# A change to a kernel

A Trainium2 kernel in raw Bass for eight cores. Each change is traced through the code before it is run; then its result is given, and at the end why.

## The inputs

From the reference program:

~~~python
kernel_name = 'mk_seq_postln_d1_jaxref_1024_330853'
def setup_inputs(seed: int = 0):
    np.random.seed(seed)
    _w = jnp.asarray
    def _L0_attn_setup():
        import jax, jax.numpy as jnp
        import numpy as np
        B, N, D_MODEL, H = (4, 2048, 1024, 16)
        key = jax.random.key(seed)
        k1, k2, k3 = jax.random.split(key, 3)
        x = jax.random.normal(k1, (B, N, D_MODEL), dtype=jnp.float32)
        Wqkv = jax.random.normal(k2, (3 * D_MODEL, D_MODEL), dtype=jnp.float32) * 0.02
        bqkv = jnp.zeros((3 * D_MODEL,), dtype=jnp.float32)
        Wo = jax.random.normal(k3, (D_MODEL, D_MODEL), dtype=jnp.float32) * 0.02
        bo = jnp.zeros((D_MODEL,), dtype=jnp.float32)
        return {'x': x, 'Wqkv': Wqkv, 'bqkv': bqkv, 'Wo': Wo, 'bo': bo}
    _L0_attn_in = _L0_attn_setup()
    def _L0_ffn_setup():
        import jax, jax.numpy as jnp
        import numpy as np
        H = 1024
        DFF = 4096
        E_ROUTED = 7
        TOP_K = 2
        def _swiglu(flat, gate_w, up_w, down_w):
            g = flat @ gate_w.T
            up = flat @ up_w.T
            return jax.nn.silu(g) * up @ down_w.T
        key = jax.random.key(seed)
        ks = jax.random.split(key, 8)
        s = 0.02
        return {'x': jax.random.normal(ks[0], (4, 2048, H), jnp.float32), 'shared_up': jax.random.normal(ks[1], (DFF, H), jnp.float32) * s, 'shared_gate': jax.random.normal(ks[2], (DFF, H), jnp.float32) * s, 'shared_down': jax.random.normal(ks[3], (H, DFF), jnp.float32) * s, 'routed_up': jax.random.normal(ks[4], (E_ROUTED, DFF, H), jnp.float32) * s, 'routed_gate': jax.random.normal(ks[5], (E_ROUTED, DFF, H), jnp.float32) * s, 'routed_down': jax.random.normal(ks[6], (E_ROUTED, H, DFF), jnp.float32) * s, 'router_w': jax.random.normal(ks[7], (E_ROUTED, H), jnp.float32) * 0.02}
    _L0_ffn_in = _L0_ffn_setup()
    _d = {
        "L0_attn_x": _L0_attn_in["x"],
        "L0_attn_Wqkv": _L0_attn_in["Wqkv"],
        "L0_attn_bqkv": _L0_attn_in["bqkv"],
        "L0_attn_Wo": _L0_attn_in["Wo"],
        "L0_attn_bo": _L0_attn_in["bo"],
        "L0_ffn_shared_up": _L0_ffn_in["shared_up"],
        "L0_ffn_shared_gate": _L0_ffn_in["shared_gate"],
        "L0_ffn_shared_down": _L0_ffn_in["shared_down"],
        "L0_ffn_routed_up": _L0_ffn_in["routed_up"],
        "L0_ffn_routed_gate": _L0_ffn_in["routed_gate"],
        "L0_ffn_routed_down": _L0_ffn_in["routed_down"],
        "L0_ffn_router_w": _L0_ffn_in["router_w"],
    }
    _x0 = _d["L0_attn_x"]
    _d["L0_attn_x"] = jax.random.normal(jax.random.fold_in(jax.random.key(seed), 1), (4, 4096, 1024), dtype=_x0.dtype)
    del _x0
    return _d
~~~

## The kernel

This version passes the check below. Parts that the changes do not touch are left out, as marked.

~~~python
import numpy as np
import concourse.bass as bass
import concourse.mybir as mybir
from concourse.bass_utils import run_bass_kernel_spmd
F32 = mybir.dt.float32
BF16 = mybir.dt.bfloat16
I32 = mybir.dt.int32
AF = mybir.ActivationFunctionType
ALU = mybir.AluOpType
AX = mybir.AxisListType
B, N, D = 4, 4096, 1024
DFF, NEXP = 4096, 7
TOK = 2048
KC = 8
PAIRS = 8
KT = 32
QCN, QW = 4, 512
NT = 16
FQN = 8
TCN = 4
TILES = (2 * TOK + NEXP * 255) // 256
NCH = 16
CHF = 256
# ... lines 24 to 32 stand in the diff
    bk_c = nc.dram_tensor("bk_c", [128, 8], F32, kind="ExternalInput").ap()
    bo_row = nc.dram_tensor("bo_row", [1, D], F32, kind="ExternalInput").ap()
    bv_row = nc.dram_tensor("bv_row", [1, D], F32, kind="ExternalInput").ap()
    ident32 = nc.dram_tensor("ident32", [128, 128], F32, kind="ExternalInput").ap()
    upper = nc.dram_tensor("upper", [128, 128], F32, kind="ExternalInput").ap()
    grid = nc.dram_tensor("grid", [128, 80], F32, kind="ExternalInput").ap()
    sgt = nc.dram_tensor("sgt", [128, KC, DFF], F32, kind="ExternalInput").ap()
    sut = nc.dram_tensor("sut", [128, KC, DFF], F32, kind="ExternalInput").ap()
    sdt = nc.dram_tensor("sdt", [128, 32, D], F32, kind="ExternalInput").ap()
# ... lines 42 to 66 stand in the diff
    bst = al("bst", [128, 2, 12], F32)
    mv = al("mv", [128, NT, 2], F32)
    lnv = al("lnv", [128, NT], F32)
    rstd = al("rstd", [128, NT], F32)
# ... lines 71 to 76 left out
    adr_i = al("adr_i", [128, 2, NT], I32)
    list_s = al("list_s", [128, BLK], I32)
    widx = al("widx", [128, TILES * NCH], I32)
    esm = al("esm", [128, 4, 8], F32)
# ... lines 81 to 87 stand in the diff
    xgT = al("xgT", [128, 2, KC, 256], BF16)
    s1r = al("s1r", [128, 2, 2, 256], BF16)
    hr = al("hr", [128, 2, 2, 256], BF16)
    y0 = nc.sbuf_base
    ystage = al("ystage", [128, 2, 2, D], F32)
# ... lines 93 to 110 left out
    acc = al("acc", [128, NT, D], F32)
# ... lines 112 to 114 left out
    wo_s = al("wo_s", [128, KC, D], BF16)
    b0 = nc.sbuf_base
    wg, wu, wd = [], [], []
    for i in range(2):
        wg.append(al(f"wg{i}", [128, KC, 512], BF16))
        wu.append(al(f"wu{i}", [128, KC, 512], BF16))
        wd.append(al(f"wd{i}", [128, 4, D], BF16))
    x1T = al("x1T", [128, KC, TOK], BF16)
    a_end = nc.sbuf_base
    assert a_end - a0 == RING * 2 * ROW and a_end <= nc.sbuf_top, (a_end, nc.sbuf_top)
    nc.sbuf_base = a0
    ring = [al(f"ring{i}", [128, ROW], BF16) for i in range(RING)]
    nc.sbuf_base = a0
# ... lines 128 to 169 stand in the diff
    bn_set, ln_set = sem("bn_set"), sem("ln_set")
    x1b_set, xt_done, x1T_set, lg_done = (
        sem("x1b_set"), sem("xt_done"), sem("x1T_set"), sem("lg_done"))
    rt_step, prb_set, rank_done, sort_step = sem("rt_step"), sem("prb_set"), sem("rank_done"), sem("sort_step")
    zero_set, list_out, list_in = sem("zero_set"), sem("list_out"), sem("list_in")
    wg_in, wu_in, wd_in = ([sem(f"{n}{i}") for i in range(2)] for n in ("wg_in", "wu_in", "wd_in"))
    g_done, u_done, silu_set, h_set = sem("g_done"), sem("u_done"), sem("silu_set"), sem("h_set")
    o_done, o_added = sem("o_done"), sem("o_added")
    ring_in = [sem(f"ring_in{i}") for i in range(RING)]
    xg_in, ck_done = sem("xg_in"), sem("ck_done")
    yt_done, yv_set, ya_set = sem("yt_done"), sem("yv_set"), sem("ya_set")
    y_out = [sem("y_out0"), sem("y_out1")]
    yg_in = [sem(f"yg_in{i}") for i in range(3)]
# ... lines 183 to 280 stand in the diff
                    t.wait_ge(z_set, 2 * (i - 1))
                for half in range(2):
                    for kc in range(KC):
                        mm = t.matmul(pb[2 * (i % 2) + half][:], attnT[:, kc, i * 128:(i + 1) * 128],
                                      wo_s[:, kc, half * 512:(half + 1) * 512],
                                      start=(kc == 0), stop=(kc == KC - 1))
                    mm.then_inc(y_done, 1)
            if 2 <= i < NT + 2:
# ... lines 289 to 292 left out
                for kc in range(KC):
                    mm = t.transpose(pbh[4 + j % 2][:, kc * 128:(kc + 1) * 128],
                                     x1b[:, j % 2, kc * 128:(kc + 1) * 128], idbf[:])
                mm.then_inc(xt_done, 1)
            if i >= 3:
                j = i - 3
                t.wait_ge(x1T_set, j + 1)
                for kc in range(KC):
                    mm = t.matmul(pb[6][:, j * 8:j * 8 + 7], x1T[:, kc, j * 128:(j + 1) * 128], rw_s[:, kc, 0:7],
                                  start=(kc == 0), stop=(kc == KC - 1))
                mm.then_inc(lg_done, 1)
        def shared_down(u):
# ... lines 305 to 307 left out
            for o in range(8):
                ts, half = o // 2, o % 2
# ... lines 310 to 313 left out
                for fsub in range(4):
                    mm = t.matmul(pb[4 + o % 4][:], hbuf[:, u % 2, fsub, ts * 128:(ts + 1) * 128],
                                  wd[par][:, fsub, half * 512:(half + 1) * 512],
                                  start=(fsub == 0), stop=(fsub == 3))
                mm.then_inc(o_done, 1)
        for u in range(SH_UNITS):
# ... lines 320 to 325 left out
            for fsub in range(4):
# ... lines 327 to 329 left out
                for kc in range(KC):
                    mm = t.matmul(pb[i % 2][:], wg[par][:, kc, fsub * 128:(fsub + 1) * 128],
                                  x1T[:, kc, tc * 512:(tc + 1) * 512], start=(kc == 0), stop=(kc == KC - 1))
                mm.then_inc(g_done, 1)
                for kc in range(KC):
                    mm = t.matmul(pb[2 + i % 2][:], wu[par][:, kc, fsub * 128:(fsub + 1) * 128],
                                  x1T[:, kc, tc * 512:(tc + 1) * 512], start=(kc == 0), stop=(kc == KC - 1))
                mm.then_inc(u_done, 1)
# ... lines 338 to 345 left out
        def gathered_transpose(tl):
# ... lines 347 to 349 left out
            for sub in range(2):
                for kc in range(KC):
                    mm = t.transpose(pbh[2 * sub + s % 2][:, kc * 128:(kc + 1) * 128],
                                     xg[:, sub, kc * 128:(kc + 1) * 128], idbf[:])
                mm.then_inc(g_done if sub == 0 else u_done, 1)
        def routed_down(k):
# ... lines 356 to 363 left out
            for fb in range(2):
                for sub in range(2):
                    for half in range(2):
                        mm = t.matmul(pb[4 + 2 * sub + half][:], hr[:, k % 2, fb, sub * 128:(sub + 1) * 128],
                                      ring[k % RING][:, 2 * KC * CHF + fb * D + half * 512:2 * KC * CHF + fb * D + half * 512 + 512],
                                      start=(c == 0 and fb == 0), stop=(c == NCH - 1 and fb == 1))
                        if c == NCH - 1 and fb == 1 and half == 1:
                            mm.then_inc(yt_done if sub == 0 else ck_done, 1)
            if c < NCH - 1:
                mm.then_inc(ck_done, 1)
        gathered_transpose(0)
        for k in range(NCK):
# ... lines 376 to 379 left out
            t.wait_ge(ring_in[k % RING], 16 * (k // RING + 1))
# ... lines 381 to 383 left out
            for part in range(2):
                for fb in range(2):
                    for kc in range(KC):
                        w0 = (part * KC + kc) * CHF + fb * 128
                        mm = t.matmul(pb[2 * part + s % 2][:, fb * 256:(fb + 1) * 256],
                                      ring[k % RING][:, w0:w0 + 128], xgT[:, tl % 2, kc, :],
                                      start=(kc == 0), stop=(kc == KC - 1))
                mm.then_inc(g_done if part == 0 else u_done, 1)
            if k > 0:
                routed_down(k - 1)
# ... lines 394 to 454 stand in the diff
                            op0=ALU.subtract, op1=ALU.mult).then_inc(x1_set, 1)
        def evict_x1T(j):
            v.wait_ge(xt_done, j + 1)
            v.tensor_copy(out=x1T[:, :, j * 128:(j + 1) * 128],
                          in_=pbh[4 + j % 2][:].rearrange("p (a b) -> p a b", a=KC)).then_inc(x1T_set, 1)
        for i in range(NT + 3):
            if i < NT:
                v.wait_ge(res_set, i + 1)
                for half in range(2):
                    v.wait_ge(y_done, 2 * i + half + 1)
                    v.tensor_tensor(out=acc[:, i, half * 512:(half + 1) * 512],
                                    in0=acc[:, i, half * 512:(half + 1) * 512],
                                    in1=pb[2 * (i % 2) + half][:], op=ALU.add).then_inc(z_set, 1)
# ... lines 468 to 471 left out
                v.bn_stats(out=bst[:, i % 2, 6:12], in_=acc[:, i, 512:1024]).then_inc(bn_set, 1)
# ... lines 473 to 489 left out
        v.reduce_max(out=vec(0), in_=L, axis=AX.X).then_inc(rt_step, 1)
# ... lines 491 to 493 left out
        v.reduce_sum(out=vec(1), in_=P, axis=AX.X).then_inc(rt_step, 1)
        v.wait_ge(rt_step, 4)
        v.reciprocal(out=vec(2), in_=vec(1)).then_inc(rt_step, 1)
        v.wait_ge(rt_step, 5)
        v.tensor_tensor(out=P, in0=P, in1=vecb(2), op=ALU.mult).then_inc(rt_step, 1)
        v.wait_ge(rt_step, 6)
        v.reduce_max(out=vec(3), in_=P, axis=AX.X).then_inc(rt_step, 1)
# ... lines 501 to 503 left out
        v.scalar_tensor_tensor(out=T1, in0=T1, scalar=-64.0, in1=iota64, op0=ALU.mult, op1=ALU.add).then_inc(sort_step, 1)
        v.wait_ge(sort_step, 2)
        v.tensor_reduce(out=vec(4), in_=T1, axis=AX.X, op=ALU.min).then_inc(sort_step, 1)
# ... lines 507 to 509 left out
        v.scalar_tensor_tensor(out=T2, in0=O1, scalar=-2.0, in1=P, op0=ALU.mult, op1=ALU.add).then_inc(rt_step, 1)
        v.wait_ge(rt_step, 9)
        v.reduce_max(out=vec(5), in_=T2, axis=AX.X).then_inc(rt_step, 1)
# ... lines 513 to 515 left out
        v.scalar_tensor_tensor(out=T1, in0=T1, scalar=-64.0, in1=iota64, op0=ALU.mult, op1=ALU.add).then_inc(sort_step, 1)
        v.wait_ge(sort_step, 5)
        v.tensor_reduce(out=vec(6), in_=T1, axis=AX.X, op=ALU.min).then_inc(sort_step, 1)
# ... lines 519 to 523 left out
        v.tensor_tensor(out=mbf[:].rearrange("p (a b) -> p a b", b=8)[:, :, 0:7], in0=O1, in1=O2,
                        op=ALU.add).then_inc(rt_step, 1)
# ... lines 526 to 528 left out
        v.reciprocal(out=vec(8), in_=vec(7)).then_inc(sort_step, 1)
# ... lines 530 to 589 left out
        def shared_add(u):
            tc = u % TCN
            for o in range(8):
                ts, half = o // 2, o % 2
# ... lines 594 to 598 left out
                dst = acc[:, tc * 4 + ts, half * 512:(half + 1) * 512]
                v.tensor_tensor(out=dst, in0=dst, in1=pb[4 + o % 4][:], op=ALU.add).then_inc(o_added, 1)
        for u in range(SH_UNITS):
            for fsub in range(4):
# ... lines 603 to 607 left out
                v.tensor_tensor(out=hbuf[:, u % 2, fsub, :], in0=s1b[:, fsub, :], in1=pb[2 + i % 2][:],
                                op=ALU.mult).then_inc(h_set, 1)
# ... lines 610 to 614 left out
        def evict_gathered(tl):
            s = gather_step(tl)
            v.wait_ge(g_done, s + 1)
            if tl >= 2:
                v.wait_ge(u_done, chunk_step((tl - 1) * NCH - 1) + 1)
# ... lines 620 to 623 left out
        def evict_tile(tl):
# ... lines 625 to 629 left out
            for half in range(2):
                v.tensor_copy(out=ystage[:, tl % 2, 0, half * 512:(half + 1) * 512],
                              in_=pb[4 + half][:]).then_inc(yv_set, 1)
        evict_gathered(0)
        for k in range(NCK):
# ... lines 635 to 642 left out
            v.tensor_tensor(out=hr[:, k % 2].rearrange("p a b -> p (a b)"),
                            in0=s1r[:, k % 2].rearrange("p a b -> p (a b)"), in1=pb[2 + s % 2][:],
                            op=ALU.mult).then_inc(h_set, 1)
# ... lines 646 to 648 left out
        def finish(i):
# ... lines 650 to 652 left out
            v.tensor_scalar(out=outb[:, i % 3, :], in0=acc[:, i, :], scalar1=mv[:, i, 0:1], scalar2=rstd[:, i:i + 1],
                            op0=ALU.subtract, op1=ALU.mult).then_inc(fo_set, 1)
        for i in range(NT):
            v.wait_ge(yg_in[i % 3], 32 * (i // 3 + 1))
            v.scalar_tensor_tensor(out=acc[:, i, :], in0=yg[:, i % 3, 0, :], scalar=vecs[:, 9, i:i + 1],
                                   in1=acc[:, i, :], op0=ALU.mult, op1=ALU.add).then_inc(f_set, 1)
            v.wait_ge(f_set, 2 * i + 1)
            v.scalar_tensor_tensor(out=acc[:, i, :], in0=yg[:, i % 3, 1, :], scalar=vecs[:, 10, i:i + 1],
                                   in1=acc[:, i, :], op0=ALU.mult, op1=ALU.add).then_inc(f_set, 1)
# ... lines 662 to 664 left out
            v.bn_stats(out=bst[:, i % 2, 0:6], in_=acc[:, i, 0:512])
            v.bn_stats(out=bst[:, i % 2, 6:12], in_=acc[:, i, 512:1024]).then_inc(fbn_set, 1)
            v.wait_ge(fbn_set, i + 1)
            v.bn_aggr(out=mv[:, i, :], in_=bst[:, i % 2, :]).then_inc(fst_set, 1)
            if i >= 1:
# ... lines 670 to 707 stand in the diff
                s.activation(out=lnv[:, i:i + 1], in_=mv[:, i, 1:2], func=AF.Ln, bias=eps_s[:]).then_inc(ln_set, 1)
                s.wait_ge(ln_set, i + 1)
                s.activation(out=rstd[:, i:i + 1], in_=lnv[:, i:i + 1], func=AF.Exp, scale=-0.5).then_inc(rstd_set, 1)
            if i >= 1:
# ... lines 712 to 716 left out
                s.copy(out=x1b[:, j % 2, :], in_=acc[:, j, :]).then_inc(x1b_set, 1)
        s.wait_ge(rt_step, 3)
        s.activation(out=prb[:, :, 0:7], in_=lgt[:, :, 0:7], func=AF.Exp).then_inc(prb_set, 1)
        for i in range(SH_STEPS):
# ... lines 721 to 723 left out
            s.activation(out=s1b[:, i % 4, :], in_=pb[i % 2][:], func=AF.Silu).then_inc(silu_set, 1)
        def evict_tile(tl):
            s.wait_ge(ck_done, (tl + 1) * NCH)
# ... lines 727 to 730 left out
            for half in range(2):
                s.copy(out=ystage[:, tl % 2, 1, half * 512:(half + 1) * 512],
                       in_=pb[6 + half][:]).then_inc(ya_set, 1)
        for k in range(NCK):
            tl, c = k // NCH, k % NCH
# ... lines 736 to 739 left out
            s.activation(out=s1r[:, k % 2].rearrange("p a b -> p (a b)"), in_=pb[st % 2][:],
# ... lines 741 to 744 left out
        for i in range(NT):
            s.wait_ge(fst_set, i + 1)
            s.activation(out=lnv[:, i:i + 1], in_=mv[:, i, 1:2], func=AF.Ln, bias=eps_s[:]).then_inc(fln_set, 1)
# ... lines 748 to 775 stand in the diff
            if fq >= 2:
                g.wait_ge(g_done, (fq - 1) * TCN * 4)
            g.dma_start(out=wg[par][:], in_=sgt[:, :, fs]).then_inc(wg_in[par], 16)
            if fq >= 2:
                g.wait_ge(u_done, (fq - 1) * TCN * 4)
            g.dma_start(out=wu[par][:], in_=sut[:, :, fs]).then_inc(wu_in[par], 16)
# ... lines 782 to 787 stand in the diff
                g.wait_ge(list_out, 16)
                g.wait_ge(rt_step, 25)
                for k in range(2):
                    for i in range(NT):
                        g.indirect_dma_start(out=slot_d, out_offset=bass.IndirectOffsetOnAxis(adr_i[:, k, i:i + 1], 0),
# ... lines 793 to 798 left out
        def gather_tokens(tl):
# ... lines 800 to 802 left out
                g.wait_ge(u_done, gather_step(tl - 1) + 1)
            for sub in range(2):
                g.indirect_dma_start(out=xg[:, sub, :], out_offset=None, in_=x1d,
# ... lines 806 to 811 stand in the diff
                g.wait_ge(o_done, (FQN - 1) * TCN * 8)
            elif k < RING:
# ... lines 814 to 820 stand in the diff
        for i in range(2):
            g.wait_ge(y_out[i], 32 * len(range(i, TILES, 2)))
        for i in range(NT):
            if i >= 3:
                g.wait_ge(f_set, 2 * (i - 2))
            for k in range(2):
# ... lines 827 to 862 stand in the diff
        for tl in range(TILES):
            y.wait_ge(yv_set, 2 * (tl + 1))
            y.dma_start(out=ybuf[tl * 256:tl * 256 + 128, :], in_=ystage[:, tl % 2, 0, :]).then_inc(y_out[tl % 2], 16)
# ... lines 866 to 879 left out
def _pack_inputs(L0_attn_x, L0_attn_Wqkv, L0_attn_bqkv, L0_attn_Wo, L0_attn_bo,
# ... lines 881 to 893 left out
    wqkv_t = np.empty((128, PAIRS, 3, KC, 128), f32)
# ... lines 895 to 898 left out
    bk = bqkv[k_rows]
# ... lines 900 to 902 left out
    bo_row = np.ascontiguousarray(bo.reshape(1, D))
    bv_row = np.ascontiguousarray(bv.reshape(1, D))
# ... lines 905 to 909 left out
    wtab = np.empty((NEXP, NCH, 128, ROW), f32)
    half = KC * CHF
    for part, w in enumerate((L0_ffn_routed_gate, L0_ffn_routed_up)):
# ... lines 913 to 916 left out
    wtab = wtab.reshape(NEXP * NCH * 128, ROW)
# ... lines 918 to 920 left out
    p = np.arange(128)[:, None]
    grid[:, 0:8] = np.arange(8)
    grid[:, 8:16] = np.arange(8) + 64
    grid[:, 16:24] = np.arange(8) * 256
    grid[:, 24:24 + TILES] = np.arange(TILES)
    grid[:, 46:46 + NCH] = np.arange(NCH) * 128 + p
    grid[:, 62:62 + NT] = np.arange(NT) * 128 + p
    shared = dict(wqkv_t=wqkv_t, wo_t=wo_t, bq_c=bq_c, bk_c=bk_c, bo_row=bo_row,
                  bv_row=bv_row, ident32=np.eye(128, dtype=f32),
                  upper=np.triu(np.ones((128, 128), f32), 1), grid=grid,
                  sgt=sgt, sut=sut, sdt=sdt, wtab=wtab, rw_t=rw_t)
    in_maps = []
# ... lines 933 to 943 stand in the diff
    nc = build_nc()
    res = run_bass_kernel_spmd(nc, in_maps, core_ids=list(range(8)))
    full = np.empty((B, N, D), np.float32)
    for c in range(8):
        full[c // 2, (c % 2) * TOK:(c % 2 + 1) * TOK] = res.results[c]["out"]
    return full
~~~

## The check

Each version is built for the chip and then run in the instruction-level simulator with its race detector on. The run must end, and the outputs must be finite and agree with the reference within bounds. A version can fail by a data race, a semaphore race, a deadlock, NaN or inf, wrong values, a read of memory that it has not written, or a refusal by the build. The simulator fills memory that was never written with NaN and refuses most reads of bytes that still belong to an earlier tile.

## Change 1, to the kernel above

~~~diff
--- before.py
+++ after.py
@@ -24,9 +24,28 @@
 ROW = 3 * KC * CHF
 RING = 8
 BLK = 2 * TILES
+ITER = PAIRS * QCN * KT
+ESN = 4
+CONVN = 4
+CONV_A = 14
+MAIN = [(kind, c) for c in range(8) for kind in (("V", "K", "Q") if c < 4 else ("V", "K"))]
+KQ = [m for m in MAIN if m[0] != "V"]
+GROUPS = []
+for m in MAIN:
+    GROUPS.append(m)
+    if m in KQ[2:]:
+        GROUPS.append(("B", KQ.index(m) - 2))
+GROUPS += [("B", 10), ("B", 11)]
+NG = len(GROUPS)
+PARTS = [(j, part) for j in range(NG) for part in range(1 if GROUPS[j][0] == "B" else 4)]
+def parts_before(i):
+    qc, kt = i // KT, i % KT
+    per = len(PARTS) // QCN
+    return per * qc + (min(per, 5 + (kt - 2) * (per - 5) // 22) if kt >= 2 else 0)
 def build_nc():
     nc = bass.Bass("TRN2", target_bir_lowering=False)
-    xkv = nc.dram_tensor("xkv", [N, D], F32, kind="ExternalInput").ap()
+    xt_in = nc.dram_tensor("xt_in", [128, 8, KC, 512], F32, kind="ExternalInput").ap()
+    xq = nc.dram_tensor("xq", [TOK, D], F32, kind="ExternalInput").ap()
     wqkv_t = nc.dram_tensor("wqkv_t", [128, PAIRS, 3, KC, 128], F32, kind="ExternalInput").ap()
     wo_t = nc.dram_tensor("wo_t", [128, KC * D], F32, kind="ExternalInput").ap()
     bq_c = nc.dram_tensor("bq_c", [128, 8], F32, kind="ExternalInput").ap()
@@ -42,25 +61,21 @@
     wtab = nc.dram_tensor("wtab", [NEXP * NCH * 128, ROW], F32, kind="ExternalInput").ap()
     rw_t = nc.dram_tensor("rw_t", [128, KC, 7], F32, kind="ExternalInput").ap()
     out = nc.dram_tensor("out", [TOK, D], F32, kind="ExternalOutput").ap()
-    rscr = nc.dram_tensor("rscr", [8, QW], F32, kind="Internal").ap()
+    wbf = nc.dram_tensor("wbf", [NEXP * NCH * 128, ROW], BF16, kind="Internal").ap()
     x1d = nc.dram_tensor("x1d", [TOK, D], BF16, kind="Internal").ap()
     slot_d = nc.dram_tensor("slot_d", [128 * BLK, 1], I32, kind="Internal").ap()
     ybuf = nc.dram_tensor("ybuf", [TILES * 256, D], F32, kind="Internal").ap()
     al = nc.alloc_sbuf_tensor
-    id32 = al("id32", [128, 128], F32)
     idbf = al("idbf", [128, 128], BF16)
     bq_s = al("bq_s", [128, 8], F32)
     bk_s = al("bk_s", [128, 8], F32)
-    ones_c = al("ones_c", [128, 1], BF16)
-    ones_r = al("ones_r", [1, 128], BF16)
     ones_m = al("ones_m", [128, 128], BF16)
     ones_f = al("ones_f", [128, 16], F32)
     upp_s = al("upp_s", [128, 128], BF16)
     grid_s = al("grid_s", [128, 80], F32)
     rw_s = al("rw_s", [128, KC, 8], BF16)
-    nm_s = al("nm_s", [128, 1], F32)
-    nm_r = al("nm_r", [1, 1], F32)
-    mh_s = al("mh_s", [1, 16], F32)
+    nm_s = al("nm_s", [128, 2], F32)
+    mh_s = al("mh_s", [128, 18], F32)
     eps_s = al("eps_s", [128, 1], F32)
     bob_s = al("bob_s", [128, D], F32)
     x1b = al("x1b", [128, 2, D], BF16)
@@ -81,7 +96,7 @@
     nc.sbuf_base = (nc.sbuf_base + 63) // 64 * 64
     r0 = nc.sbuf_base
     attnT = al("attnT", [128, PAIRS, TOK], BF16)
-    xT = al("xT", [128, 2, KC, TOK], BF16)
+    xT = al("xT", [128, 8, KC, 512], BF16)
     r0_end = nc.sbuf_base
     nc.sbuf_base = r0
     xg = al("xg", [128, 2, D], BF16)
@@ -128,42 +143,36 @@
     yg = al("yg", [128, 3, 2, D], F32)
     outb = al("outb", [128, 3, D], F32)
     nc.sbuf_base = b0
-    K_p = al("K_p", [128, N], BF16)
-    V_p = al("V_p", [128, KT, 130], BF16)
-    q_p = al("q_p", [128, TOK], BF16)
-    sq2 = al("sq2", [128, TOK], BF16)
+    K_p = al("K_p", [128, 2, N], BF16)
+    V_p = al("V_p", [128, 2, KT, 192], BF16)
+    q_p = al("q_p", [128, 2, TOK], BF16)
     wqkv_s = al("wqkv_s", [128, 2, 3, KC, 128], BF16)
-    es = al("es", [128, 2, 3, QW], BF16)
-    den_s = al("den_s", [128, QW], F32)
-    rcpb = al("rcpb", [128, 4, QW], F32)
-    xload = al("xload", [128, 2, D], BF16)
-    stg = al("stg", [128, QW], BF16)
-    bvr_s = al("bvr_s", [1, D], BF16)
+    es = al("es", [128, ESN, 1024], BF16)
+    sq = al("sq", [128, 4, QW], BF16)
+    avs = al("avs", [128, 2, QW], F32)
+    rcp = al("rcp", [128, QW], F32)
+    bvb_s = al("bvb_s", [128, D], BF16)
     assert nc.sbuf_base <= a_end
     pz = nc.psum_base
     pb = [nc.alloc_psum_tensor(f"pb{i}", [128, 512], F32) for i in range(8)]
     nc.psum_base = pz
     pbh = [nc.alloc_psum_tensor(f"pbh{i}", [128, 1024], BF16) for i in range(8)]
     nc.psum_base = pz
-    pTb = nc.alloc_psum_tensor("pTb", [128, 2048], BF16)
+    ps = [nc.alloc_psum_tensor(f"ps{i}", [128, 1024], F32) for i in range(2)]
     nc.psum_base = pz + 8
     g_iota, g_iota64, g_thr = 0, 8, 16
     g_tile, g_row, g_tok = 24, 46, 62
     sem = nc.alloc_semaphore
-    x_in = [sem("x_in0"), sem("x_in1")]
+    x_in = [sem(f"x_in{i}") for i in range(8)]
     const_in, constb_in, const_set = sem("const_in"), sem("constb_in"), sem("const_set")
-    tr_done, tr_copied = sem("tr_done"), sem("tr_copied")
+    bvb_in, bob_in = sem("bvb_in"), sem("bob_in")
     wqkv_in = [sem("wqkv_in0"), sem("wqkv_in1")]
-    k_done, k_copied = sem("k_done"), sem("k_copied")
-    v_done, v_copied = sem("v_done"), sem("v_copied")
-    q_done, q_copied = sem("q_done"), sem("q_copied")
-    sq_set, sqsum_done, mx_set = sem("sq_set"), sem("sqsum_done"), sem("mx_set")
+    proj_done, proj_copied, sq_set, mx_set = sem("proj_done"), sem("proj_copied"), sem("sq_set"), sem("mx_set")
     mx_step, ln_step, nm_set = sem("mx_step"), sem("ln_step"), sem("nm_set")
-    nm_out, nm_in = sem("nm_out"), sem("nm_in")
     s_done, exp_done, av_done = sem("s_done"), sem("exp_done"), sem("av_done")
-    rcp_set, rcp_out, rcp_in = sem("rcp_set"), sem("rcp_out"), sem("rcp_in")
-    attn_set, stg_out = sem("attn_set"), sem("stg_out")
+    avs_set, rcp_set, attn_set = sem("avs_set"), sem("rcp_set"), sem("attn_set")
     x1d_out = [sem("x1d_out0"), sem("x1d_out1")]
+    conv_out = [sem(f"conv_out{i}") for i in range(CONVN)]
     res_in, res_set = sem("res_in"), sem("res_set")
     y_done, z_set, st_set, rstd_set, x1_set = (
         sem("y_done"), sem("z_set"), sem("st_set"), sem("rstd_set"), sem("x1_set"))
@@ -183,98 +192,72 @@
     f_set, fst_set, fbn_set, fln_set, frs_set, fo_set = (
         sem("f_set"), sem("fst_set"), sem("fbn_set"), sem("fln_set"), sem("frs_set"), sem("fo_set"))
     store_out = [sem(f"store_out{i}") for i in range(3)]
-    NQK = QCN * KT * 2
     SH_UNITS = FQN * TCN
     SH_STEPS = SH_UNITS * 4
     NCK = TILES * NCH
-    def s_index(hp, qc, kc, h2):
-        return ((hp * QCN + qc) * KT + kc) * 2 + h2 + 1
     def chunk_step(k):
         t, c = k // NCH, k % NCH
         return SH_STEPS + 1 + 17 * t + c + (1 if c == NCH - 1 and t < TILES - 1 else 0)
     def gather_step(t):
         return SH_STEPS if t == 0 else SH_STEPS + 17 * t - 1
     def tensor_program(t):
-        t.wait_ge(const_in, 16 * 5)
-        t.wait_ge(constb_in, 16 * 5)
-        for n in range(256):
-            tt, kc = n // KC, n % KC
-            if kc == 0:
-                t.wait_ge(x_in[tt % 2], 16 * (tt // 2 + 1))
-            if n >= 2:
-                t.wait_ge(tr_copied, n - 1)
-            po = (n % 2) * 1024
-            t.transpose(pTb[:, po:po + 128], xload[:, tt % 2, kc * 128:(kc + 1) * 128],
-                        idbf[:]).then_inc(tr_done, 1)
+        def project(hp, j, part):
+            kind, c = GROUPS[j]
+            n = hp * NG + j
+            bank = pb[6 + n % 2]
+            if part == 0:
+                if n >= 2:
+                    t.wait_ge(proj_copied, n - 1)
+                if kind == "B":
+                    t.wait_ge(sq_set, hp * 12 + c + 1)
+                else:
+                    t.wait_ge(x_in[c], 16)
+            if kind == "B":
+                mm = t.matmul(bank[:], ones_m[:], sq[:, c % 4, :], start=True, stop=True)
+            elif kind == "V":
+                for kc in range(KC):
+                    mm = t.matmul(bank[:, part * 128:(part + 1) * 128], xT[:, c, kc, part * 128:(part + 1) * 128],
+                                  wqkv_s[:, hp % 2, 2, kc, :], start=(kc == 0), stop=(kc == KC - 1))
+            else:
+                for kc in (2 * part, 2 * part + 1):
+                    mm = t.matmul(bank[:], wqkv_s[:, hp % 2, 1 if kind == "K" else 0, kc, :], xT[:, c, kc, :],
+                                  start=(kc == 0), stop=(kc == KC - 1))
+            if kind == "B" or part == 3:
+                mm.then_inc(proj_done, 1)
         t.wait_ge(const_set, 1)
-        t.wait_ge(tr_copied, 256)
-        for hp in range(PAIRS):
-            wpar = hp % 2
-            t.wait_ge(wqkv_in[wpar], 16 * (hp // 2 + 1))
-            if hp > 0:
-                t.wait_ge(exp_done, hp * NQK)
-            for ncn in range(8):
-                bank = ncn % 2
-                if ncn >= 2:
-                    t.wait_ge(k_copied, hp * 8 + ncn - 1)
-                for kc in range(KC):
-                    mm = t.matmul(pb[bank][:], wqkv_s[:, wpar, 1, kc, :],
-                                  xT[:, ncn // 4, kc, (ncn % 4) * 512:(ncn % 4 + 1) * 512],
-                                  start=(kc == 0), stop=(kc == KC - 1))
-                mm.then_inc(k_done, 1)
-            for kt in range(KT):
-                bank = 2 + kt % 2
-                if kt >= 2:
-                    t.wait_ge(v_copied, hp * KT + kt - 1)
-                for kc in range(KC):
-                    t.matmul(pb[bank][:, 0:128], xT[:, kt // 16, kc, (kt % 16) * 128:(kt % 16 + 1) * 128],
-                             wqkv_s[:, wpar, 2, kc, :], start=(kc == 0), stop=False)
-                t.matmul(pb[bank][:, 0:128], ones_r[:], bvr_s[0:1, hp * 128:(hp + 1) * 128],
-                         start=False, stop=True).then_inc(v_done, 1)
-            if hp > 0:
-                t.wait_ge(attn_set, hp * 8)
-            for qc in range(QCN):
-                bank = 4 + qc % 2
-                if qc >= 2:
-                    t.wait_ge(q_copied, hp * 4 + qc - 1)
-                for kc in range(KC):
-                    mm = t.matmul(pb[bank][:], wqkv_s[:, wpar, 0, kc, :],
-                                  xT[:, 0, kc, qc * 512:(qc + 1) * 512],
-                                  start=(kc == 0), stop=(kc == KC - 1))
-                mm.then_inc(q_done, 1)
-            for ch in range(12):
-                mb = 6 + ch % 2
-                if ch % 4 == 0:
-                    t.wait_ge(sq_set, hp * 3 + ch // 4 + 1)
-                if ch >= 2:
-                    t.wait_ge(mx_set, hp * 12 + ch - 1)
-                t.matmul(pb[mb][0:1, :], ones_c[:], sq2[:, (ch % 4) * 512:(ch % 4 + 1) * 512],
-                         start=True, stop=True).then_inc(sqsum_done, 1)
-            t.wait_ge(k_copied, hp * 8 + 8)
-            t.wait_ge(v_copied, (hp + 1) * KT)
-            t.wait_ge(q_copied, hp * 4 + 4)
-            t.wait_ge(mx_set, hp * 12 + 12)
-            for qc in range(QCN):
-                if qc >= 2:
-                    t.wait_ge(attn_set, hp * 8 + 2 * (qc - 1))
-                for kc in range(KT + 2):
-                    for h2 in range(2):
-                        if kc < KT:
-                            hs = slice(h2 * 64, h2 * 64 + 64)
-                            if s_index(0, qc, kc, h2) > 4:
-                                t.wait_ge(exp_done, s_index(hp, qc, kc, h2) - 4)
-                            t.matmul(pb[2 * h2 + kc % 2][:], K_p[hs, kc * 128:(kc + 1) * 128],
-                                     q_p[hs, qc * 512:(qc + 1) * 512],
-                                     start=True, stop=True).then_inc(s_done, 1)
-                    if kc >= 2:
-                        ka = kc - 2
-                        for h2 in range(2):
-                            t.wait_ge(exp_done, s_index(hp, qc, ka, h2))
-                            t.matmul(pb[4 + (2 * qc + h2) % 4][0:65, :], V_p[:, ka, h2 * 65:h2 * 65 + 65],
-                                     es[:, h2, ka % 3, :], start=(ka == 0),
-                                     stop=(ka == KT - 1)).then_inc(av_done, 1)
+        t.wait_ge(wqkv_in[0], 16)
+        for j, part in PARTS:
+            project(0, j, part)
+        for it in range(ITER + 2):
+            hp, qc, kt = it // (QCN * KT), it // KT % QCN, it % KT
+            if it < ITER:
+                if qc == 0 and kt == 0:
+                    t.wait_ge(proj_copied, NG * (hp + 1))
+                if it >= 2:
+                    t.wait_ge(exp_done, it - 1)
+                for h2 in range(2):
+                    hs = slice(h2 * 64, h2 * 64 + 64)
+                    t.matmul(pb[2 * (it % 2) + h2][:], K_p[hs, hp % 2, kt * 128:(kt + 1) * 128],
+                             q_p[hs, hp % 2, qc * 512:(qc + 1) * 512],
+                             start=True, stop=True).then_inc(s_done, 1)
+            if it >= 2:
+                ia = it - 2
+                ka, pa = ia % KT, ia // (QCN * KT) % 2
+                t.wait_ge(exp_done, ia + 1)
+                if ka == 0 and ia > 0:
+                    t.wait_ge(avs_set, 2 * (ia // KT))
+                t.matmul(pb[4][:], V_p[:, pa, ka, 0:128], es[:, ia % ESN, 0:512],
+                         start=(ka == 0), stop=(ka == KT - 1))
+                t.matmul(pb[5][:], V_p[:, pa, ka, 64:192], es[:, ia % ESN, 512:1024],
+                         start=(ka == 0), stop=(ka == KT - 1)).then_inc(av_done, 1)
+            if it < ITER and hp + 1 < PAIRS:
+                i = it % (QCN * KT)
+                if i == 0:
+                    t.wait_ge(wqkv_in[(hp + 1) % 2], 16 * ((hp + 1) // 2 + 1))
+                for j, part in PARTS[parts_before(i):parts_before(i + 1)]:
+                    project(hp + 1, j, part)
         t.wait_ge(attn_set, PAIRS * 8)
-        t.wait_ge(stg_out, 16 * PAIRS * QCN)
+        t.wait_ge(constb_in, 16 * 4)
         for i in range(NT + 3):
             if i < NT:
                 if i >= 2:
@@ -394,61 +377,84 @@
         routed_down(NCK - 1)
     def vector_program(v):
         v.memset(eps_s[:], 1e-5)
-        v.memset(ones_c[:], 1.0)
-        v.memset(ones_r[:], 1.0)
         v.memset(ones_m[:], 1.0)
         v.memset(ones_f[:], 1.0)
         v.memset(zero_i[:], 0).then_inc(zero_set, 1)
-        v.memset(V_p[:, :, 64:65], 1.0)
-        v.memset(V_p[:, :, 129:130], 1.0).then_inc(const_set, 1)
+        v.memset(V_p[:, :, :, 64:128], 1.0).then_inc(const_set, 1)
         v.wait_ge(const_set, 1)
-        v.wait_ge(const_in, 16 * 5)
+        v.wait_ge(const_in, 16 * 3)
+        v.wait_ge(bvb_in, 16)
         v.tensor_copy(out=tok_i[:], in_=grid_s[:, g_tok:g_tok + NT]).then_inc(zero_set, 1)
-        for hp in range(PAIRS):
-            for ncn in range(8):
-                v.wait_ge(k_done, hp * 8 + ncn + 1)
-                v.tensor_scalar(out=K_p[:, ncn * 512:(ncn + 1) * 512], in0=pb[ncn % 2][:],
-                                scalar1=bk_s[:, hp:hp + 1], scalar2=None, op0=ALU.add).then_inc(k_copied, 1)
-            if hp > 0:
-                v.wait_ge(av_done, hp * NQK)
-            for kt in range(KT):
-                v.wait_ge(v_done, hp * KT + kt + 1)
-                v.tensor_copy(out=bass.AP(V_p, kt * 130, [[KT * 130, 128], [65, 2], [1, 64]]),
-                              in_=pb[2 + kt % 2][:, 0:128]).then_inc(v_copied, 1)
-            for qc in range(QCN):
-                v.wait_ge(q_done, hp * 4 + qc + 1)
-                v.tensor_scalar(out=q_p[:, qc * 512:(qc + 1) * 512], in0=pb[4 + qc % 2][:],
-                                scalar1=bq_s[:, hp:hp + 1], scalar2=None, op0=ALU.add).then_inc(q_copied, 1)
-            for ch in range(12):
-                v.wait_ge(sqsum_done, hp * 12 + ch + 1)
-                v.reduce_max(out=mh_s[0:1, ch:ch + 1], in_=pb[6 + ch % 2][0:1, :], axis=AX.X).then_inc(mx_set, 1)
-            v.wait_ge(mx_set, hp * 12 + 12)
-            v.reduce_max(out=mh_s[0:1, 12:13], in_=mh_s[0:1, 0:4], axis=AX.X)
-            v.reduce_max(out=mh_s[0:1, 13:14], in_=mh_s[0:1, 4:12], axis=AX.X).then_inc(mx_step, 1)
-            v.wait_ge(mx_step, hp * 2 + 1)
-            v.tensor_tensor(out=mh_s[0:1, 14:15], in0=mh_s[0:1, 12:13], in1=mh_s[0:1, 13:14],
+        def evict_projection(hp, j):
+            kind, c = GROUPS[j]
+            n = hp * NG + j
+            bank = pb[6 + n % 2]
+            v.wait_ge(proj_done, n + 1)
+            if j == 0 and hp >= 2:
+                v.wait_ge(s_done, 2 * QCN * KT * (hp - 1))
+                v.wait_ge(av_done, QCN * KT * (hp - 1))
+            if kind == "V":
+                v.tensor_tensor(out=V_p[:, hp % 2, 4 * c:4 * c + 4, :].rearrange("p a (b d) -> p a b d", b=3)[:, :, 0:3:2, :],
+                                in0=bank[:].rearrange("p (a b d) -> p a b d", a=4, b=2),
+                                in1=bvb_s[:, hp * 128:(hp + 1) * 128].rearrange("p (b d) -> p b d", b=2)
+                                .unsqueeze(1).broadcast_to([128, 4, 2, 64]),
+                                op=ALU.add).then_inc(proj_copied, 1)
+            elif kind == "B":
+                if hp > 0:
+                    v.wait_ge(mx_step, 2 * hp)
+                bk, bc = KQ[c]
+                col = bc if bk == "Q" else 4 + bc
+                v.reduce_max(out=mh_s[:, col:col + 1], in_=bank[:], axis=AX.X).then_inc(proj_copied, 1)
+            else:
+                b = KQ.index((kind, c))
+                dst = (K_p if kind == "K" else q_p)[:, hp % 2, c * 512:(c + 1) * 512]
+                bias = (bk_s if kind == "K" else bq_s)[:, hp:hp + 1]
+                v.tensor_scalar(out=dst, in0=bank[:], scalar1=bias, scalar2=None, op0=ALU.add).then_inc(proj_copied, 1)
+                v.wait_ge(proj_copied, n + 1)
+                if hp * 12 + b >= 4:
+                    m = hp * 12 + b - 4
+                    v.wait_ge(proj_done, m // 12 * NG + GROUPS.index(("B", m % 12)) + 1)
+                v.tensor_tensor(out=sq[:, b % 4, :], in0=dst, in1=dst, op=ALU.mult).then_inc(sq_set, 1)
+        def bound(hp):
+            v.wait_ge(proj_copied, NG * (hp + 1))
+            v.reduce_max(out=mh_s[:, 12:13], in_=mh_s[:, 0:4], axis=AX.X)
+            v.reduce_max(out=mh_s[:, 13:14], in_=mh_s[:, 4:12], axis=AX.X).then_inc(mx_step, 1)
+            v.wait_ge(mx_step, 2 * hp + 1)
+            v.tensor_tensor(out=mh_s[:, 14:15], in0=mh_s[:, 12:13], in1=mh_s[:, 13:14],
                             op=ALU.mult).then_inc(mx_step, 1)
-            v.wait_ge(ln_step, hp * 2 + 2)
-            v.tensor_scalar(out=nm_r[:], in0=nm_r[:], scalar1=-0.125, scalar2=None,
+            v.wait_ge(ln_step, 2 * hp + 2)
+            if hp >= 2:
+                v.wait_ge(exp_done, QCN * KT * (hp - 1))
+            v.tensor_scalar(out=nm_s[:, hp % 2:hp % 2 + 1], in0=mh_s[:, 15:16], scalar1=-0.125, scalar2=None,
                             op0=ALU.mult).then_inc(nm_set, 1)
-            for qc in range(QCN):
-                for h2 in range(2):
-                    j = (hp * QCN + qc) * 2 + h2
-                    bank = pb[4 + (2 * qc + h2) % 4]
-                    rs = (2 * qc + h2) % 4
-                    v.wait_ge(av_done, s_index(hp, qc, KT - 1, h2))
-                    if j > 0:
-                        v.wait_ge(rcp_out, 16 * j)
-                    v.reciprocal(out=den_s[64:65, :], in_=bank[64:65, :]).then_inc(rcp_set, 1)
-                    v.wait_ge(rcp_in, 16 * (j + 1))
-                    if h2 == 0:
-                        v.tensor_tensor(out=attnT[0:64, hp, qc * 512:(qc + 1) * 512], in0=bank[0:64, :],
-                                        in1=rcpb[0:64, rs, :], op=ALU.mult).then_inc(attn_set, 1)
-                    else:
-                        if j > 1:
-                            v.wait_ge(stg_out, 16 * (hp * QCN + qc))
-                        v.tensor_tensor(out=stg[0:64, :], in0=bank[0:64, :], in1=rcpb[0:64, rs, :],
-                                        op=ALU.mult).then_inc(attn_set, 1)
+        def evict_attention(n):
+            hp, qs = n // QCN, slice(n % QCN * 512, n % QCN * 512 + 512)
+            v.wait_ge(av_done, KT * (n + 1))
+            if n > 0:
+                v.wait_ge(attn_set, 2 * n)
+            v.tensor_copy(out=avs[:, 0, :], in_=pb[4][:]).then_inc(avs_set, 1)
+            v.tensor_copy(out=avs[:, 1, :], in_=pb[5][:]).then_inc(avs_set, 1)
+            v.wait_ge(avs_set, 2 * n + 2)
+            v.reciprocal(out=rcp[0:64, :], in_=avs[64:128, 0, :])
+            v.reciprocal(out=rcp[64:128, :], in_=avs[0:64, 1, :]).then_inc(rcp_set, 1)
+            v.wait_ge(rcp_set, n + 1)
+            v.tensor_tensor(out=attnT[0:64, hp, qs], in0=avs[0:64, 0, :], in1=rcp[0:64, :],
+                            op=ALU.mult).then_inc(attn_set, 1)
+            v.tensor_tensor(out=attnT[64:128, hp, qs], in0=avs[64:128, 1, :], in1=rcp[64:128, :],
+                            op=ALU.mult).then_inc(attn_set, 1)
+        for j in range(NG):
+            evict_projection(0, j)
+        bound(0)
+        for it in range(ITER + 2):
+            hp, i = it // (QCN * KT), it % (QCN * KT)
+            if it >= 2 and (it - 1) % KT == 0:
+                evict_attention((it - 2) // KT)
+            if it < ITER and hp + 1 < PAIRS:
+                for j, part in PARTS[parts_before(i):parts_before(i + 1)]:
+                    if part == 3 or GROUPS[j][0] == "B":
+                        evict_projection(hp + 1, j)
+                if i == 122:
+                    bound(hp + 1)
         def normalise(i):
             v.wait_ge(rstd_set, i + 1)
             v.tensor_scalar(out=acc[:, i, :], in0=acc[:, i, :], scalar1=mv[:, i, 0:1], scalar2=rstd[:, i:i + 1],
@@ -670,38 +676,23 @@
                 finish(i - 1)
         finish(NT - 1)
     def scalar_program(s):
-        for n in range(256):
-            tt, kc = n // KC, n % KC
-            s.wait_ge(tr_done, n + 1)
-            s.copy(out=xT[:, tt // 16, kc, (tt % 16) * 128:(tt % 16 + 1) * 128],
-                   in_=pTb[:, (n % 2) * 1024:(n % 2) * 1024 + 128]).then_inc(tr_copied, 1)
-        for hp in range(PAIRS):
-            s.wait_ge(q_copied, hp * 4 + 4)
-            if hp > 0:
-                s.wait_ge(sqsum_done, hp * 12)
-            s.activation(out=sq2[:], in_=q_p[:], func=AF.Square).then_inc(sq_set, 1)
-            for half in range(2):
-                s.wait_ge(sqsum_done, hp * 12 + half * 4 + 4)
-                s.wait_ge(k_copied, hp * 8 + 8)
-                s.activation(out=sq2[:], in_=K_p[:, half * 2048:(half + 1) * 2048],
-                             func=AF.Square).then_inc(sq_set, 1)
-            s.wait_ge(mx_step, hp * 2 + 2)
-            s.activation(out=mh_s[0:1, 15:16], in_=mh_s[0:1, 14:15], func=AF.Ln).then_inc(ln_step, 1)
-            s.wait_ge(ln_step, hp * 2 + 1)
-            if hp > 0:
-                s.wait_ge(nm_out, 16 * hp)
-            s.activation(out=nm_r[:], in_=mh_s[0:1, 15:16], func=AF.Exp, scale=0.5).then_inc(ln_step, 1)
-            s.wait_ge(nm_in, 16 * (hp + 1))
-            for qc in range(QCN):
-                for kc in range(KT):
-                    for h2 in range(2):
-                        s.wait_ge(s_done, s_index(hp, qc, kc, h2))
-                        if kc >= 3:
-                            s.wait_ge(av_done, s_index(hp, qc, kc - 3, h2))
-                        elif hp * QCN + qc > 0:
-                            s.wait_ge(av_done, s_index(hp, qc - 1, (30, 31, 29)[kc], h2))
-                        s.activation(out=es[:, h2, kc % 3, :], in_=pb[2 * h2 + kc % 2][:], func=AF.Exp,
-                                     scale=0.125, bias=nm_s[:]).then_inc(exp_done, 1)
+        def bound_root(hp):
+            s.wait_ge(mx_step, 2 * hp + 2)
+            s.activation(out=mh_s[:, 15:16], in_=mh_s[:, 14:15], func=AF.Ln).then_inc(ln_step, 1)
+            s.wait_ge(ln_step, 2 * hp + 1)
+            s.activation(out=mh_s[:, 15:16], in_=mh_s[:, 15:16], func=AF.Exp, scale=0.5).then_inc(ln_step, 1)
+        bound_root(0)
+        for it in range(ITER):
+            hp, i = it // (QCN * KT), it % (QCN * KT)
+            if i == 0:
+                s.wait_ge(nm_set, hp + 1)
+            s.wait_ge(s_done, 2 * (it + 1))
+            if it >= ESN:
+                s.wait_ge(av_done, it - ESN + 1)
+            s.activation(out=es[:, it % ESN, :], in_=ps[it % 2][:], func=AF.Exp, scale=0.125,
+                         bias=nm_s[:, hp % 2:hp % 2 + 1]).then_inc(exp_done, 1)
+            if i == 124 and hp + 1 < PAIRS:
+                bound_root(hp + 1)
         for i in range(NT + 1):
             if i < NT:
                 s.wait_ge(st_set, i + 1)
@@ -748,28 +739,36 @@
             s.wait_ge(fln_set, i + 1)
             s.activation(out=rstd[:, i:i + 1], in_=lnv[:, i:i + 1], func=AF.Exp, scale=-0.5).then_inc(frs_set, 1)
     def gpsimd_program(g):
+        n_conv = NEXP * NCH
+        def convert(b0, b1):
+            for b in range(b0, b1):
+                if b >= CONVN:
+                    g.wait_ge(conv_out[b % CONVN], 16 * (b // CONVN))
+                g.dma_start(out=wbf[b * 128:(b + 1) * 128, :].rearrange("p (a b) -> p a b", b=2048),
+                            in_=wtab[b * 128:(b + 1) * 128, :].rearrange("p (a b) -> p a b", b=2048)
+                            ).then_inc(conv_out[b % CONVN], 16)
+        g.dma_start(out=wqkv_s[:, 0], in_=wqkv_t[:, 0, :, :, :]).then_inc(wqkv_in[0], 16)
+        for c in range(8):
+            g.dma_start(out=xT[:, c], in_=xt_in[:, c]).then_inc(x_in[c], 16)
+            if c == 0:
+                g.dma_start(out=bvb_s[:], in_=bass.AP(bv_row.tensor, 0, [[0, 128], [1, D]])).then_inc(bvb_in, 16)
+        g.dma_start(out=wqkv_s[:, 1], in_=wqkv_t[:, 1, :, :, :]).then_inc(wqkv_in[1], 16)
         g.dma_start(out=idbf[:], in_=ident32).then_inc(constb_in, 16)
         g.dma_start(out=upp_s[:], in_=upper).then_inc(constb_in, 16)
-        g.dma_start(out=bvr_s[:], in_=bv_row).then_inc(constb_in, 16)
         g.dma_start(out=rw_s[:, :, 0:7], in_=rw_t).then_inc(constb_in, 16)
         g.dma_start(out=wo_s[:].rearrange("p a b -> p (a b)"), in_=wo_t).then_inc(constb_in, 16)
-        for tt in range(32):
-            if tt >= 2:
-                g.wait_ge(tr_copied, 8 * (tt - 1))
-            g.dma_start(out=xload[:, tt % 2, :],
-                        in_=xkv[tt * 128:(tt + 1) * 128, :]).then_inc(x_in[tt % 2], 16)
-        for hp in range(PAIRS):
-            if hp >= 2:
-                g.wait_ge(q_done, 4 * (hp - 1))
+        for hp in range(2, PAIRS):
+            g.wait_ge(proj_done, NG * (hp - 1))
             g.dma_start(out=wqkv_s[:, hp % 2], in_=wqkv_t[:, hp, :, :, :]).then_inc(wqkv_in[hp % 2], 16)
-        g.wait_ge(q_done, 4 * PAIRS)
+            convert((hp - 2) * CONV_A, (hp - 1) * CONV_A)
+        g.wait_ge(proj_done, NG * PAIRS)
         for i in range(NT):
-            g.dma_start(out=acc[:, i, :], in_=xkv[i * 128:(i + 1) * 128, :]).then_inc(res_in, 16)
+            g.dma_start(out=acc[:, i, :], in_=xq[i * 128:(i + 1) * 128, :]).then_inc(res_in, 16)
+        g.wait_ge(bob_in, 16)
         for i in range(NT):
             g.wait_ge(res_in, 16 * NT)
             g.tensor_tensor(out=acc[:, i, :], in0=acc[:, i, :], in1=bob_s[:], op=ALU.add).then_inc(res_set, 1)
         g.wait_ge(attn_set, PAIRS * 8)
-        g.wait_ge(stg_out, 16 * PAIRS * QCN)
         for fq in range(FQN):
             par = fq % 2
             fs = slice(fq * 512, (fq + 1) * 512)
@@ -782,6 +781,7 @@
             if fq >= 2:
                 g.wait_ge(o_done, (fq - 1) * TCN * 8)
             g.dma_start(out=wd[par][:], in_=sdt[:, 4 * fq:4 * fq + 4, :]).then_inc(wd_in[par], 16)
+            convert(6 * CONV_A + fq * (n_conv - 6 * CONV_A) // FQN, 6 * CONV_A + (fq + 1) * (n_conv - 6 * CONV_A) // FQN)
             if fq == 1:
                 g.wait_ge(zero_set, 2)
                 g.dma_start(out=slot_d.rearrange("(p b) o -> p (b o)", p=128), in_=zero_i[:]).then_inc(list_out, 16)
@@ -806,6 +806,8 @@
                                      in_offset=bass.IndirectOffsetOnAxis(list_s[:, 2 * tl + sub:2 * tl + sub + 1], 0),
                                      ).then_inc(xg_in, 16)
         gather_tokens(0)
+        for i in range(CONVN):
+            g.wait_ge(conv_out[i], 16 * len(range(i, n_conv, CONVN)))
         for k in range(NCK):
             tl, c = k // NCH, k % NCH
             if k < 3:
@@ -814,7 +816,7 @@
                 g.wait_ge(o_done, SH_UNITS * 8)
             else:
                 g.wait_ge(ck_done, k - RING + 1)
-            g.indirect_dma_start(out=ring[k % RING][:], out_offset=None, in_=wtab,
+            g.indirect_dma_start(out=ring[k % RING][:], out_offset=None, in_=wbf,
                                  in_offset=bass.IndirectOffsetOnAxis(widx[:, k:k + 1], 0)).then_inc(ring_in[k % RING], 16)
             if c == 9 and tl < TILES - 1:
                 gather_tokens(tl + 1)
@@ -827,36 +829,10 @@
                 g.indirect_dma_start(out=yg[:, i % 3, k, :], out_offset=None, in_=ybuf,
                                      in_offset=bass.IndirectOffsetOnAxis(slot_i[:, k, i:i + 1], 0)).then_inc(yg_in[i % 3], 16)
     def sync_program(y):
-        y.dma_start(out=id32[:], in_=ident32).then_inc(const_in, 16)
         y.dma_start(out=bq_s[:], in_=bq_c).then_inc(const_in, 16)
         y.dma_start(out=bk_s[:], in_=bk_c).then_inc(const_in, 16)
         y.dma_start(out=grid_s[:], in_=grid).then_inc(const_in, 16)
-        y.dma_start(out=bob_s[:], in_=bass.AP(bo_row.tensor, 0, [[0, 128], [1, D]])).then_inc(const_in, 16)
-        for hp in range(PAIRS):
-            y.wait_ge(nm_set, hp + 1)
-            y.dma_start(out=bass.AP(rscr.tensor, 7 * QW, [[QW, 1], [1, 1]]), in_=nm_r[:]).then_inc(nm_out, 16)
-            y.wait_ge(nm_out, 16 * (hp + 1))
-            if hp > 0:
-                y.wait_ge(exp_done, hp * NQK)
-            y.dma_start(out=nm_s[:], in_=bass.AP(rscr.tensor, 7 * QW, [[0, 128], [1, 1]])).then_inc(nm_in, 16)
-            y.wait_ge(nm_in, 16 * (hp + 1))
-            for qc in range(QCN):
-                for h2 in range(2):
-                    j = (hp * QCN + qc) * 2 + h2
-                    rs = j % 4
-                    y.wait_ge(rcp_set, j + 1)
-                    y.dma_start(out=bass.AP(rscr.tensor, rs * QW, [[QW, 1], [1, QW]]),
-                                in_=den_s[64:65, :]).then_inc(rcp_out, 16)
-                    y.wait_ge(rcp_out, 16 * (j + 1))
-                    if j >= 4:
-                        y.wait_ge(attn_set, j - 3)
-                    y.dma_start(out=rcpb[:, rs, :],
-                                in_=bass.AP(rscr.tensor, rs * QW, [[0, 128], [1, QW]])).then_inc(rcp_in, 16)
-                    y.wait_ge(rcp_in, 16 * (j + 1))
-                y.wait_ge(attn_set, j + 1)
-                y.dma_start(out=attnT[64:128, hp, qc * 512:(qc + 1) * 512],
-                            in_=stg[0:64, :]).then_inc(stg_out, 16)
-                y.wait_ge(stg_out, 16 * (hp * QCN + qc + 1))
+        y.dma_start(out=bob_s[:], in_=bass.AP(bo_row.tensor, 0, [[0, 128], [1, D]])).then_inc(bob_in, 16)
         for i in range(NT):
             y.wait_ge(x1b_set, i + 1)
             y.dma_start(out=x1d[i * 128:(i + 1) * 128, :], in_=x1b[:, i % 2, :]).then_inc(x1d_out[i % 2], 16)
@@ -933,11 +909,9 @@
     for c in range(8):
         b, h = c // 2, c % 2
         xb = x[b]
-        if h == 0:
-            xr = np.ascontiguousarray(xb)
-        else:
-            xr = np.ascontiguousarray(np.concatenate([xb[TOK:], xb[:TOK]], 0))
-        in_maps.append(dict(shared, xkv=xr))
+        own, other = xb[h * TOK:(h + 1) * TOK], xb[(1 - h) * TOK:(2 - h) * TOK]
+        xt = np.concatenate([own, other], 0).T.reshape(KC, 128, 8, 512).transpose(1, 2, 0, 3)
+        in_maps.append(dict(shared, xt_in=np.ascontiguousarray(xt), xq=np.ascontiguousarray(own)))
     return in_maps
 def kernel(**inputs):
     in_maps = _pack_inputs(**inputs)
~~~

### Trace

1. Hunks in order.
   - Constants: `GROUPS`, `PARTS`, `parts_before` schedule the next pair's projections inside attention.
   - Inputs: `xt_in` (transposed), `xq`; DRAM `wbf` in bf16 replaces `rscr`.
   - SBUF: `xT` is [128,8,KC,512]. `K_p`, `V_p`, `q_p` are doubled; `es` has 4 slots; `sq`, `avs`, `rcp`, `bvb_s` are new.
   - PSUM: `ps[0..1]` lie over banks 0-1 and 2-3.
   - Semaphores: `proj_done`, `proj_copied`, `avs_set`, `conv_out`, `bvb_in`, `bob_in`, eight `x_in`.
   - Tensor, vector and scalar: attention phase rewritten.
   - GpSimd: input loads, weight conversion, ring gathers from `wbf`.
   - Sync: round trips through `rscr` and `stg` removed.
   - Host: packing of `xt_in` and `xq`.

2. Space after `b0`, in bytes per partition: K_p 16384, V_p 2·32·192·2 = 24576, q_p 8192, wqkv_s 12288, es 8192, sq 4096, avs 4096, rcp 2048, bvb_s 2048. The sum is 81920. The overlay is 2·24576 + 32768 (x1T) = 81920, so `assert nc.sbuf_base <= a_end` holds with equality. With wo_s 16384 the span is 98304 = 8·2·6144. xT stays 65536 bytes, and the constants ahead shrink by `id32` and others.

3. Schedule counts. MAIN has 4·3 + 4·2 = 20 groups and KQ has 12. B groups number 10 + 2 = 12, so NG = 32. PARTS is 80 + 12 = 92 and `per` is 23. `parts_before(1)` = 0, `(2)` = 5, `(24)` = 23, `(32)` = 23, `(120)` = 69 + 23 = 92. Every part of a pair is issued by i = 119, none lost or repeated. Vector's `bound` sits at i = 122 and scalar's root at 124.

4. Banks 6 and 7. Group n writes `pb[6 + n % 2]` after `proj_copied >= n-1`, which means group n-2 is evicted, the previous user of that bank. Could four V parts in one bank damage each other through `start=(kc == 0)`? They run one after another; each finishes its eight matmuls first. The Trainium skill, on PSUM, says `first_mm` clears bits and not data, so finished columns survive. K and Q split kc as 2part, 2part+1 with one start; matmuls in between go to other banks.

5. Score banks. At `it`, S waits `exp_done >= it-1`, so exp it-2, the reader of `ps[it%2]`, is finished. Exp `it` waits `s_done >= 2(it+1)` and covers both heads' banks. For es, exp it=4 writes slot 0 after `av_done >= 1`, the AV of ia=0; in the middle, exp 500 waits 497, AV 496, again slot 0. The row tiles at partitions 0 and 64 write different banks.

6. AV. `V_p` per key tile is [V0 | ones | V1]. Columns 0:128 put head 0 in rows 0-63 of pb4 and its denominator in rows 64-127; columns 64:192 put the denominator in rows 0-63 of pb5 and head 1 in rows 64-127. At ka = 0, `avs_set >= 2*(ia//KT)` protects both banks: ia=32 needs 2, both copies of n=0. `av_done` sits on the second matmul; the TensorE page says matmuls complete in program order, so pb4 is covered.

7. Does the eviction break a partition rule? `v.reciprocal(out=rcp[0:64, :], in_=avs[64:128, 0, :])` has one input, starting in quadrant 2, with output in quadrant 0. The Trainium skill, on VectorE, keeps separate start quadrants for inputs and outputs, and such an instruction is at most held. The hang needs two SBUF inputs in different quadrants; each multiply starts both inputs at 0 or both at 64. RAW is closed by `avs_set >= 2n+2` and `rcp_set >= n+1`; reuse of avs and rcp by `attn_set >= 2n`. After n=31, attn_set is 64 = `PAIRS * 8`.

8. V eviction operands. Output free dims are (4,2,64) with steps 192, 128, 1; the PSUM input is contiguous; `bvb_s` broadcasts over 4. Three free dims each and a single PSUM input are legal. `bvb_in` is awaited before. The ones are set by a strided memset over 64:128, never overwritten since the slice `0:3:2` takes b = 0 and 2.

9. Reuse of the doubled buffers. Pair 2 overwrites half 0: at j=0 vector waits `s_done >= 256` and `av_done >= 128`, all of pair 0. Tensor reaches AV 127 at it = 129, before that iteration's projection parts, so the wait can be met. Pair 7 waits 1536 and 768, pairs 0 to 5. `wqkv_s[hp%2]` is reloaded after `proj_done >= NG*(hp-1)`. For pair 2 that is 32, all of pair 0.

10. `sq` and the bound. Evicting b=4 needs B(0) done; B(0) follows KQ[2] in GROUPS, ahead of KQ[4]. B(c) on tensor waits for sq c, evicted from an earlier group. No cycle arises. `mh_s` columns for the next pair wait `mx_step >= 2*hp`. Could scalar's Ln overwrite column 15 while vector still reads it? Scalar passed `nm_set >= hp+1` at that pair's start, after vector's read. `nm_s` column hp%2 waits for all exps of pair hp-2.

11. Deadlock around the bound. Vector stops at i=122 for `ln_step`; scalar supplies it after exp 124. Exp 124 needs S 124 and AV 121; tensor's evictions through i=119 are already in vector's past. Tensor then starts the next pair, while scalar holds for `nm_set`, which vector issues. At it=129 vector wants av_done 128, and tensor gives it before needing `avs_set` 8 at it=130. In the prologue, tensor and vector follow one group order. All pass.

12. Removed waits. Tensor drops `const_in`, but in the attention phase and for its constants reads only DMA data guarded by `x_in`, `wqkv_in` and later `constb_in` 64 (four loads). Vector's `const_in` 48 matches bq, bk, grid. bob has its own wait ahead of the GpSimd add. `stg_out` guarded a DMA that is gone. The lines that might still name `ones_c` or `id32` are partly left out; no printed line does.

13. Overlays after attention. wg, wu and wd cover exactly K_p, V_p, q_p (49152 bytes) and load after `attn_set` 64, when S and AV are over. x1T covers wqkv_s through bvb_s, whose readers precede tensor's own `attn_set` wait or sit earlier on vector, where `attn_set` 64 covers them; vector's x1T writes wait for `xt_done`, which tensor raises after that wait. acc loads after `proj_done` 256, past the last xT read.

14. Conversion. 84 blocks are issued in pairs 2-7, then 84 + fq·28//8 up to 112; each reuse waits for its semaphore's previous DMA. Ring gathers come after 16·28 on all four. The fp32-to-bf16 cast is issued from GpSimd, which the DMA page requires.

15. Host. `concat(own, other).T` reshaped (8,128,8,512) and transposed (1,2,0,3) gives partition, chunk, kc, token, matching `xT[:, c, kc, :]`; Q uses chunks 0-3, the own tokens.

16. No fault stands. The riskiest new access is overwriting the alternate K_p/V_p half during attention, closed by `v.wait_ge(av_done, QCN * KT * (hp - 1))` with its `s_done` twin; the exact space fit comes second. The forecast is a pass, with remaining doubt over lines left out and builder acceptance of the strided broadcast views.

Verdict before the run: it passes the check (chance of passing: 86 in 100).

### Result

The version read memory that it had not written, or went out of bounds.

~~~text
RuntimeError: Attempt to read data for psum tensor ps0 (id: 17) accessed memory that's potentially conflicting with
  - pb0 (line 157, 
~~~

## Trying a fix

The message refuses a read made through `ps0` because its bytes are still held by `pb0`; line 157 is the `pb` allocation in the changed file, so it names the earlier owner. The new score matmuls write `pb[2 * (it % 2) + h2][:]`, while the new exponent reads `ps[it % 2][:]`. At `it` = 0 these are banks 0 and 1 for the write and `ps0` over both for the read; odd iterations repeat it with `pb2`, `pb3` and `ps1`. `exp_done` and `s_done` order the accesses, but no wait changes the owner. The repair must write and read the scores under one handle. Writing halves of `ps` keeps the single 1024-wide exponent and one bank per matmul. Banks 4 to 7 already use `pb` on both sides in printed attention code.

~~~diff
--- before.py
+++ after.py
@@ -238,5 +238,5 @@
                 for h2 in range(2):
                     hs = slice(h2 * 64, h2 * 64 + 64)
-                    t.matmul(pb[2 * (it % 2) + h2][:], K_p[hs, hp % 2, kt * 128:(kt + 1) * 128],
+                    t.matmul(ps[it % 2][:, h2 * 512:(h2 + 1) * 512], K_p[hs, hp % 2, kt * 128:(kt + 1) * 128],
                              q_p[hs, hp % 2, qc * 512:(qc + 1) * 512],
                              start=True, stop=True).then_inc(s_done, 1)
~~~

Both halves of each `ps` tensor are now written before `s_done` reaches `2 * (it + 1)`, so the exponent reads bytes owned by its own handle. Bank addresses, counts and space stay as they were: 512 fp32 columns fill one bank. After attention, `pb[0]` to `pb[3]` are written whole before they are read. A fault later in the attention loop or in the weight conversion may have been hidden by this early stop. A pass is likely. Chance of passing: 84 in 100.

The patched version passed the check.

The run confirms that one handle for write and read satisfies the check, and that no later fault was hidden in the simulated run; the patched version was not run on a chip. It quiets the check: banks, values, waits and instruction order stay as they were. It adds no order and gives up neither an overlap nor a part of the change. Two reads through the `pb` halves would also match the names, but would split the single exponent.

## Why change 1 failed

The check states the rule: most reads of bytes that still belong to an earlier tile are refused. The tensor's name decides, since the repair changes neither an address nor a semaphore. Before the change, attention scores were both written and read through `pb`, and the input transposes through `pTb`, so in the printed attention phase no read went through a name other than the one that wrote the bytes.

A chip would likely not be harmed by the failing version (not run): both names give the same addresses, each matmul stays in one 2 KiB bank, and `s_done`, attached to the matmuls, orders the read; the Trainium skill's PSUM page calls such engine-attached increments completion signals.

The trace in hindsight. Step 5 stopped short: it checked "Exp `it` waits `s_done >= 2(it+1)` and covers both heads' banks" by bank and semaphore only, and both hold. Step 1 had already recorded that `ps[0..1]` lie over banks 0-1 and 2-3, yet no step asked under which name those bytes are written before scalar reads them. Searching the diff for `ps[` finds one use, the read in scalar. With the check's own text, that was enough to predict the stop at the first exp.

Step 16 named the alternate `K_p`/`V_p` half as the riskiest access and so inherited the omission; its "No fault stands" is false. In step 11, "AV 121" is right only as a count: exp 124 waits for `av_done >= 121`, which by the numbering of step 5 is AV 120. Step 3's counts (NG 32, 92 parts, 23 per quarter) and step 2's 81920 bytes recount correctly, and the patched version leaves them as they are.

To carry over. When a change adds a second tensor over bytes that another tensor already covers, in PSUM or SBUF, check for each read that the same tensor name wrote those bytes last; matching addresses and a correct semaphore do not satisfy this simulator.
